# A change to a kernel

A Trainium2 kernel in raw Bass. Each change is traced through the code before it is run; then its result is given, and at the end why.

## The inputs

From the reference program:

~~~python
kernel_name = 'mk_xattn_seq_d4_seqx_r8_3917e2'
~~~

The reference program's inputs, by name, type and shape:

~~~text
x: float32 [2, 512, 128]
ctx_512: float32 [2, 77, 64]
mask_BxSxS_ik0: int32 [2, 512, 512]
mask_Bx1xS2_if1: int32 [2, 1, 77]
L0_xattn_Wq: float32 [128, 128]
L0_xattn_bq: float32 [128]
L0_xattn_Wk: float32 [64, 128]
L0_xattn_bk: float32 [128]
L0_xattn_Wv: float32 [64, 128]
L0_xattn_bv: float32 [128]
L0_xattn_gamma: float32 [128]
L0_xattn_beta: float32 [128]
L1_xattn_Wq: float32 [128, 128]
L1_xattn_bq: float32 [128]
L1_xattn_Wk: float32 [64, 128]
L1_xattn_bk: float32 [128]
L1_xattn_Wv: float32 [64, 128]
L1_xattn_bv: float32 [128]
L1_xattn_Wo: float32 [128, 128]
L1_xattn_bo: float32 [128]
L2_xattn_norm_g: float32 [128]
L2_xattn_norm_b: float32 [128]
L2_xattn_sa_kv: float32 [6, 128, 2048]
L2_xattn_sa_q: float32 [6, 128, 1024]
L2_xattn_sa_ow: float32 [6, 1024, 128]
L2_xattn_sa_ob: float32 [6, 128]
L2_xattn_ca_kv: float32 [6, 64, 2048]
L2_xattn_ca_q: float32 [6, 128, 1024]
L2_xattn_ca_ow: float32 [6, 1024, 128]
L2_xattn_ca_ob: float32 [6, 128]
L2_xattn_ff_w1: float32 [6, 128, 512]
L2_xattn_ff_b1: float32 [6, 512]
L2_xattn_ff_w2: float32 [6, 512, 128]
L2_xattn_ff_b2: float32 [6, 128]
L2_xattn_pre_g: float32 [6, 128]
L2_xattn_pre_b: float32 [6, 128]
L3_xattn_Wq: float32 [128, 128]
L3_xattn_bq: float32 [128]
L3_xattn_Wk: float32 [64, 128]
L3_xattn_bk: float32 [128]
L3_xattn_Wv: float32 [64, 128]
L3_xattn_bv: float32 [128]
L3_xattn_gamma: float32 [128]
L3_xattn_beta: float32 [128]
~~~

## The kernel

This version passes the check below. Parts that the changes do not touch are left out, as marked.

~~~python
from contextlib import ExitStack
import concourse.bass as bass
from concourse import mybir
F32 = mybir.dt.float32
I32 = mybir.dt.int32
ALU = mybir.AluOpType
ACT = mybir.ActivationFunctionType
AX = mybir.AxisListType.X
B, T, E = 2, 512, 128
M, CD = 77, 64
L, H, D, FF = 6, 16, 64, 512
P = 128
NT = B * T // P
TB = T // P
NPAIR = H * D // P
NF = FF // P
KEYS = T - P
BIG = 1.0e30
PAD = 3.0e38
EPS_LATENT, EPS_DEC = 1e-6, 1e-5
RSQRT_SEED = 0x5F3759DF
NEWTON = 3
SLOTS = 4
class Ring:
    def __init__(self, name, order):
        self.name = name
        self.index = {e: i for i, e in enumerate(order)}
        self.total = [(len(order) + 1) // 2, len(order) // 2]
        assert len(self.index) == len(order)
    def bank(self, event):
        return self.index[event] % 2
    def count(self, event):
        return self.index[event] // 2 + 1
    def full(self, event):
        return f"{self.name}_work_full{self.bank(event)}"
    def free(self, event):
        return f"{self.name}_work_free{self.bank(event)}"
    def value(self, event, l):
        return l * self.total[self.bank(event)] + self.count(event)
FOLD = [(k, i) for k in ("tq", "tk", "tv") for i in (0, 1)] + [(k, i) for k in ("m", "n") for i in range(4)]
class Stream:
    def __init__(self, name, wide, cross):
        self.name, self.wide, self.cross = name, wide, cross
        self.groups = H if wide else H // TB
        self.heads = 1 if wide else TB
        self.per_batch = self.groups * TB
        self.chunks = B * self.per_batch
        self.key_base = 0 if wide else KEYS
        self.first = [("G", 0), ("G", 1)]
        self.plan = [[] for _ in range(self.chunks + TB)]
        self.norm = [[] for _ in range(self.chunks + TB + 1)]
        second = self.per_batch
        if cross:
            self.normalise(0, 1, fin=True)
        else:
            self.normalise(0, 1, fin=False)
        self.normalise(second + TB, 0, fin=True)
        for g in range(B * self.groups):
            if g > 1:
                self.plan[TB * g - 7].append(("G", g))
            self.plan[TB * g].append(("V", g))
        if not cross:
            for i, e in enumerate(FOLD):
                self.plan[i].append(e)
        self.ring = Ring(name, self.first + [e for step in self.plan for e in step])
    def normalise(self, at, b, fin):
        if fin:
            self.plan[at].append(("fin", b))
        for k in range(5):
            self.norm[at + fin + k].append((b, k))
        self.plan[at + fin + 5].append(("xn", b))
    def where(self, n):
        g, qt = divmod(n, TB)
        return g, qt, g // self.groups, g % self.groups
SELF_ALL = Stream("self_all", True, False)
SELF_LAST = Stream("self_last", False, False)
CROSS = Stream("cross", False, True)
TOP = Ring("top", FOLD + [("xn", 0)])
FFN = Ring("ffn", [("fin", 1), ("xn", 1)])
vector_empties = {(s.ring.name, e) for s in (SELF_ALL, SELF_LAST, CROSS) for e in s.ring.index
                  if e[0] in ("V", "fin", "n")} | {("ffn", ("fin", 1))}
out_index = {("self_all", 0): 0, ("self_last", 0): 0, ("cross", 1): 1, ("cross", 0): 2, ("ffn", 1): 3}
xn_index = {("top", 0): 0, ("self_all", 1): 1, ("self_last", 1): 1, ("self_all", 0): 2, ("self_last", 0): 2,
            ("cross", 1): 3, ("cross", 0): 4, ("ffn", 1): 5}
SELF_W = 16 * 5
def build(nc, a, out, force_all=False):
    with ExitStack() as ctx:
        def sb(name, shape, dt=F32):
            return ctx.enter_context(nc.sbuf_tensor(name, shape, dt))
        sems = {}
        def sem(name):
            if name not in sems:
                sems[name] = ctx.enter_context(nc.semaphore(name))
            return sems[name]
        ident = sb("ident", [P, P])
        ones = sb("ones", [P, 1])
        X = sb("X", [P, NT, E])
        XN = sb("XN", [P, NT, E])
        XT = sb("XT", [P, B * T])
        ctx_in = sb("ctx_in", [P, B, CD])
        ctxT = sb("ctxT", [P, B, P])
        self_bias = sb("self_bias", [P, NT, T])
        cmask_i = sb("cmask_i", [P, B, M], I32)
        cross_bias = sb("cross_bias", [P, B, P])
        stats = sb("stats", [P, NT, 6])
        mv = sb("mv", [P, NT, 2])
        veps = sb("veps", [P, NT])
# ... lines 108 to 112 left out
        wkT = sb("wkT", [P, NPAIR, E])
        wvT = sb("wvT", [P, NPAIR, E])
        Ms, Mc = sb("Ms", [P, H, E]), sb("Mc", [P, H, E])
        Ns, Nc = sb("Ns", [P, H, E]), sb("Nc", [P, H, E])
        G = sb("G", [P, 2, T])
        V = sb("V", [P, 2, TB, E])
        Sm = sb("Sm", [P, SLOTS, T])
        Pb = sb("Pb", [P, SLOTS, T])
        PT = sb("PT", [P, 2, TB, T])
        mn = sb("mn", [P, SLOTS, TB])
        sums = sb("sums", [P, SLOTS, TB])
        rsum = sb("rsum", [P, SLOTS, TB])
# ... lines 125 to 127 left out
        caq, cakv = sb("caq", [P, H * D]), sb("cakv", [P, 2 * H * D])
# ... lines 129 to 134 left out
        OUTER = ["L0", "L1", "L3"]
# ... lines 136 to 150 left out
        OP = sb("OP", [P, B, T])
# ... lines 152 to 156 left out
        def bank(name):
            return ctx.enter_context(nc.psum_tensor(name, [P, T], F32))
        S_ps = [bank("S0"), bank("S1")]
        T_ps = [bank("T0"), bank("T1")]
        O_ps = [bank("O0"), bank("O1")]
        W_ps = [bank("W0"), bank("W1")]
        def tiles(ap):
            return ap.rearrange("p (t e) -> p t e", e=P)
        def row(v):
            return v.rearrange("(a n) -> a n", a=1).broadcast_to([P, v.shape[0]])
        def col(v):
            return v.rearrange("(p a) -> p a", a=1)
        block = ctx.enter_context(nc.Block())
        @block.sync
        def _(sp):
            sp.dma_start(X[:], a["x"].rearrange("b (t p) e -> p (b t) e", p=P)).then_inc(sem("x_in"), 16)
            for b in range(B):
                sp.dma_start(ctx_in[0:M, b, :], a["ctx_512"][b]).then_inc(sem("ctx_in"), 16)
            for s in OUTER:
                w = f"{s}_xattn_"
                for dst, src in ((wq[s][:], a[w + "Wq"]), (wk[s][:], a[w + "Wk"]), (wv[s][:], a[w + "Wv"]),
                                 (bq[s][:], col(a[w + "bq"])), (bk[s][:], col(a[w + "bk"])),
                                 (bv[s][:], row(a[w + "bv"]))):
                    sp.dma_start(dst, src).then_inc(sem("outer_in" + s), 16)
                if s == "L1":
                    sp.dma_start(wo1[:], a[w + "Wo"]).then_inc(sem("outer_inL1"), 16)
                    sp.dma_start(bo1[:], row(a[w + "bo"])).then_inc(sem("outer_inL1"), 16)
                else:
                    sp.dma_start(gam[s][:], row(a[w + "gamma"])).then_inc(sem("outer_in" + s), 16)
                    sp.dma_start(bet[s][:], row(a[w + "beta"])).then_inc(sem("outer_in" + s), 16)
                if s == "L0":
                    sp.dma_start(self_bias[:].bitcast(I32), a["mask_BxSxS_ik0"].rearrange("b (t p) k -> p (b t) k", p=P))\
                      .then_inc(sem("mask_in"), 16)
                    sp.dma_start(cmask_i[:], a["mask_Bx1xS2_if1"].rearrange("b a m -> a b m").broadcast_to([P, B, M]))\
                      .then_inc(sem("mask_in"), 16)
                    sp.dma_start(norm_g[:], col(a["L2_xattn_norm_g"])).then_inc(sem("norm_in"), 16)
                    sp.dma_start(norm_b[:], col(a["L2_xattn_norm_b"])).then_inc(sem("norm_in"), 16)
            def layer(name, l):
                v = a["L2_xattn_" + name]
                v = v[bass.ds(l, 1)]
                return v.rearrange("a p n -> p (a n)") if len(v.shape) == 3 else v
            def heads(name, l):
                return a["L2_xattn_" + name][bass.ds(l, 1)].rearrange("a (g p) n -> p (a g) n", p=P)
            def load_self(l):
                for dst, src in ((saq[:], layer("sa_q", l)), (sakv[:], layer("sa_kv", l)),
                                 (saow[0:D, :, 0, :], heads("sa_ow", l)[0:D]), (saow[D:P, :, 1, :], heads("sa_ow", l)[D:P]),
                                 (sob[:], layer("sa_ob", l).broadcast_to([P, E]))):
                    sp.dma_start(dst, src).then_inc(sem("self_w"), 16)
            def load_cross(l):
                for dst, src in ((caq[:], layer("ca_q", l)), (cakv[0:CD, :], layer("ca_kv", l)),
                                 (caow[0:D, :, 0, :], heads("ca_ow", l)[0:D]), (caow[D:P, :, 1, :], heads("ca_ow", l)[D:P]),
                                 (cob[:], layer("ca_ob", l).broadcast_to([P, E]))):
                    sp.dma_start(dst, src).then_inc(sem("cross_w"), 16)
            def load_ff(l):
                for dst, src in ((w1[:], layer("ff_w1", l)),
# ... lines 212 to 215 left out
                                 (pre_b[:], layer("pre_b", l).rearrange("a p -> p a"))):
                    sp.dma_start(dst, src, allow_slow_non_contiguous=True).then_inc(sem("ff_w"), 16)
            sp.wait_ge(sem("pads_zero"), 1)
            load_self(0)
            load_cross(0)
            load_ff(0)
            with sp.Fori(0, L - 1) as l:
                sp.wait_ge(sem("out_sum"), 4 * l + 1)
                load_self(l + 1)
                sp.wait_ge(sem("out_sum"), 4 * l + 3)
                load_cross(l + 1)
                sp.wait_ge(sem("ff_done"), l + 1)
                load_ff(l + 1)
            for b in range(B):
                sp.wait_ge(sem("out_ready"), b + 1)
                sp.dma_start(out[b].rearrange("(t p) e -> p t e", p=P), X[:, b * TB:(b + 1) * TB, :])\
                  .then_inc(sem("out_done"), 16)
            sp.wait_ge(sem("out_done"), 32)
        @block.gpsimd
        def _(gp):
            nc.gpsimd.memset(saow[D:P, :, 0, :], 0.0).then_inc(sem("gp_pad"), 1)
            nc.gpsimd.memset(saow[0:D, :, 1, :], 0.0).then_inc(sem("gp_pad"), 1)
            nc.gpsimd.memset(caow[D:P, :, 0, :], 0.0).then_inc(sem("gp_pad"), 1)
            nc.gpsimd.memset(caow[0:D, :, 1, :], 0.0).then_inc(sem("gp_pad"), 1)
            nc.gpsimd.memset(cakv[CD:P, :], 0.0).then_inc(sem("gp_pad"), 1)
            nc.gpsimd.memset(wqT[D:P, :, 0, :], 0.0).then_inc(sem("gp_pad"), 1)
            nc.gpsimd.memset(wqT[0:D, :, 1, :], 0.0).then_inc(sem("gp_pad"), 1)
            gp.wait_ge(sem("gp_pad"), 7)
            nc.gpsimd.memset(ident[:], 0.0).then_inc(sem("gp_zero"), 1)
            nc.gpsimd.memset(ones[:], 1.0).then_inc(sem("gp_zero"), 1)
            nc.gpsimd.memset(ctxT[:], 0.0).then_inc(sem("gp_zero"), 1)
            nc.gpsimd.memset(cross_bias[:], PAD).then_inc(sem("gp_zero"), 1)
            gp.wait_ge(sem("gp_zero"), 4)
            nc.gpsimd.affine_select(out=ident[:], in_=ident[:], compare_op=ALU.not_equal, fill=1.0, base=0,
                                    pattern=[[-1, P]], channel_multiplier=1).then_inc(sem("consts"), 1)
            gp.wait_ge(sem("consts"), 1)
            nc.gpsimd.memset(carrier[:], 0.0).then_inc(sem("pads_zero"), 1)
        @block.tensor
        def _(pe):
            def transposes(src, bank, n, name):
                for t in range(TB):
                    last = nc.tensor.transpose(bank[:, t * P:(t + 1) * P], src[:, n * TB + t, :], ident[:])
                last.then_inc(sem(name), 1)
            def to_features(src, name):
                for b in range(B):
                    pe.wait_ge(sem(name + "_src"), b + 1)
                    transposes(src, T_ps[b], b, name + "_turned")
            def outer_projections(s, full, nb):
                pe.wait_ge(sem("outer_in" + s), 16 * 8)
                for b in range(B):
                    pe.wait_ge(sem(nb + "_xt"), b + 1)
                    nc.tensor.matmul(W_ps[b][:], wq[s][:], XT[:, b * T:(b + 1) * T], start=True, stop=True)\
                      .then_inc(sem(s + "_q"), 1)
                nc.tensor.matmul(S_ps[0][:, 0:B * P], wk[s][:], ctxT[0:CD].rearrange("c b m -> c (b m)"),
                                 start=True, stop=True).then_inc(sem(s + "_k"), 1)
                for b in range(B):
                    last = nc.tensor.matmul(S_ps[1][:, b * P:(b + 1) * P], ctxT[0:CD, b, :], wv[s][:],
                                            start=True, stop=True)
                last.then_inc(sem(s + "_v"), 1)
            def token_softmax(s, nb):
                outer_projections(s, None, nb)
                for b in range(B):
                    pe.wait_ge(sem(s + "_qk_sb"), 3 + 0 * b)
                    nc.tensor.matmul(O_ps[b][0:M, :], kT[:, b, 0:M], qT[:, b * T:(b + 1) * T],
                                     start=True, stop=True).then_inc(sem(s + "_scores"), 1)
                for b in range(B):
                    pe.wait_ge(sem(s + "_weights"), b + 1)
                    pe.wait_ge(sem(s + "_v_sb"), 1)
                    for t in range(TB):
                        last = nc.tensor.matmul(W_ps[b][:, t * P:(t + 1) * P], OP[0:M, b, t * P:(t + 1) * P],
                                                vo[0:M, b, :], start=True, stop=True)
                    last.then_inc(sem(s + "_pred"), 1)
            pe.wait_ge(sem("consts"), 1)
            pe.wait_ge(sem("ctx_in"), 16 * B)
            for b in range(B):
                last = nc.tensor.transpose(S_ps[0][0:CD, b * P:b * P + M], ctx_in[0:M, b, :], ident[0:M, 0:M])
            last.then_inc(sem("ctx_turned"), 1)
            pe.wait_ge(sem("x_in"), 16)
            for b in range(B):
                transposes(X, T_ps[b], b, "A_turned")
            pe.wait_ge(sem("ctx_sb"), 1)
            token_softmax("L0", "A")
            to_features(X, "B")
            outer_projections("L1", None, "B")
# ... lines 300 to 325 left out
            def read(ring, events, l, to_fill=None):
                need = [0, 0]
                for e in events:
                    need[ring.bank(e)] = max(need[ring.bank(e)], ring.count(e))
                if to_fill is not None:
                    k = ring.bank(to_fill)
                    need[k] = max(need[k], ring.count(to_fill) - 1)
                for k in range(2):
                    if need[k]:
                        pe.wait_ge(sem(f"{ring.name}_work_free{k}"), l * ring.total[k] + need[k])
            def pair_tiles(w, i):
                return [(j, w[:, (i * TB + j) * P:(i * TB + j + 1) * P]) for j in range(TB)]
            def work(ring, event, l, q, kv, ow, M, N, st=None):
                what, i = event
                w = W_ps[ring.bank(event)]
                before = []
                if event == ("m", 0):
                    before = [(k, j) for k in ("tq", "tk") for j in range(2)]
                elif event == ("n", 0):
                    before = [("tv", 0), ("tv", 1)]
                elif what == "G" and i == st.groups and not st.cross:
                    before = [("xn", 1)]
                read(ring, before, l, to_fill=event)
                if what in ("tq", "tk", "tv"):
                    src = {"tq": q, "tk": kv, "tv": kv[:, H * D:]}[what]
                    for j, cols in pair_tiles(src, i):
                        last = nc.tensor.transpose(w[:, j * P:(j + 1) * P], cols, ident[:])
                elif what in ("m", "n"):
                    for j in range(2):
                        p = 2 * i + j
                        lhs, rhs = (wkT, wqT) if what == "m" else (wvT, ow)
                        last = nc.tensor.matmul(w[:, j * 2 * E:(j + 1) * 2 * E], lhs[:, p, :],
                                                rhs[:, p, :, :].rearrange("p h e -> p (h e)"), start=True, stop=True)
                elif what == "G":
                    b, g = divmod(i, st.groups)
                    if st.wide:
                        last = nc.tensor.matmul(w[:], M[:, g, :], XT[:, b * T:(b + 1) * T], start=True, stop=True)
                    else:
                        keys = ctxT[:, b, :] if st.cross else XT[:, b * T + KEYS:(b + 1) * T]
                        for j in range(TB):
                            last = nc.tensor.matmul(w[:, j * P:(j + 1) * P], M[:, g * TB + j, :], keys,
                                                    start=True, stop=True)
                elif what == "V":
                    b, g = divmod(i, st.groups)
                    if st.wide:
                        for j in range(TB):
                            last = nc.tensor.matmul(w[:, j * P:(j + 1) * P],
                                                    XT[:, b * T + j * P:b * T + (j + 1) * P], N[:, g, :],
                                                    start=True, stop=True)
                    else:
                        keys = ctxT[:, b, :] if st.cross else XT[:, b * T + KEYS:(b + 1) * T]
                        last = nc.tensor.matmul(w[:], keys, N[:, g * TB:(g + 1) * TB, :].rearrange("p h e -> p (h e)"),
                                                start=True, stop=True)
                elif what == "fin":
                    pe.wait_ge(sem("oT_sb"), l * 2 * B + out_index[ring.name, i] + 1)
                    for t in range(TB):
                        last = nc.tensor.transpose(w[:, t * P:(t + 1) * P], oT[:, i, t * P:(t + 1) * P], ident[:])
                else:
                    pe.wait_ge(sem("xn_ready"), l * 3 * B + xn_index[ring.name, i] + 1)
                    for t in range(TB):
                        last = nc.tensor.transpose(w[:, t * P:(t + 1) * P], XN[:, i * TB + t, :], ident[:])
                last.then_inc(sem(ring.full(event)), 1)
            def all_read(ring, l):
                for k in range(2):
                    pe.wait_ge(sem(f"{ring.name}_work_free{k}"), l * ring.total[k] + ring.total[k])
            def attention(st, l):
                C, ring = st.chunks, st.ring
                M, N = (Mc, Nc) if st.cross else (Ms, Ns)
                def do(event):
                    work(ring, event, l, caq, cakv, caow, M, N, st)
                def scores(n):
                    g, qt, b, _ = st.where(n)
                    if qt == 0:
                        read(ring, [("G", g)] + [("xn", 1)] * (n == st.per_batch), l)
                    if n >= 2:
                        pe.wait_ge(sem(f"{st.name}_masked"), l * C + n - 1)
                    nc.tensor.matmul(S_ps[n % 2][:], XT[:, (b * TB + qt) * P:(b * TB + qt + 1) * P], G[:, g % 2, :],
                                     start=True, stop=True).then_inc(sem(f"{st.name}_scores"), 1)
                def turn(n):
                    pe.wait_ge(sem(f"{st.name}_weights"), l * C + n + 1)
                    if n >= 2:
                        pe.wait_ge(sem(f"{st.name}_turned_sb"), l * C + n - 1)
                    for t in range(TB):
                        last = nc.tensor.transpose(T_ps[n % 2][:, t * P:(t + 1) * P],
                                                   Pb[:, n % SLOTS, t * P:(t + 1) * P], ident[:])
                    last.then_inc(sem(f"{st.name}_turned"), 1)
                def attend(n):
                    g, blk = n // TB - 1, n % TB
                    b, gb = divmod(g, st.groups)
                    if blk == 0:
                        pe.wait_ge(sem(f"{st.name}_turned_sb"), l * C + (g + 1) * TB)
                        read(ring, [("V", g)], l)
                    last_of_batch = gb == st.groups - 1 and blk == TB - 1
                    last = nc.tensor.matmul(O_ps[b][:], V[:, g % 2, blk, :], PT[:, g % 2, blk, :],
                                            start=(gb == 0 and blk == 0), stop=last_of_batch)
                    last.then_inc(sem("out_sum" if last_of_batch else f"{st.name}_attended"), 1)
                for event in st.first:
                    do(event)
                for n in range(SLOTS):
                    scores(n)
                for n in range(C + TB):
                    if n + SLOTS < C:
                        scores(n + SLOTS)
                    if n >= TB:
                        attend(n)
                    if n < C:
                        turn(n)
                    for event in st.plan[n]:
                        do(event)
                all_read(ring, l)
# ... lines 436 to 438 left out
            with pe.Fori(0, L) as l:
                pe.wait_ge(sem("self_w"), SELF_W * l + SELF_W)
                for event in TOP.index:
                    work(TOP, event, l, saq, sakv, saow, Ms, Ns)
                all_read(TOP, l)
                pe.wait_ge(sem("cross_w"), SELF_W * l + SELF_W)
                with pe.If(general > 0):
                    attention(SELF_ALL, l)
                with pe.Else():
# ... lines 448 to 450 left out
                def hidden(b, f):
                    i = b * NF + f
                    if i >= 2:
                        pe.wait_ge(sem("hidden_sb"), l * B * NF + i - 1)
                    nc.tensor.matmul(S_ps[i % 2][:], w1[:, f * P:(f + 1) * P], XT[:, b * T:(b + 1) * T],
                                     start=True, stop=True).then_inc(sem("hidden"), 1)
                def ff_out(b):
                    pe.wait_ge(sem("hidden_sb"), l * B * NF + (b + 1) * NF)
                    for t in range(TB):
                        for f in range(NF):
                            last = nc.tensor.matmul(T_ps[b][:, t * P:(t + 1) * P], hT[:, b, f, t * P:(t + 1) * P],
                                                    w2[:, f, :], start=(f == 0), stop=(f == NF - 1))
                    last.then_inc(sem("ff_out"), 1)
# ... lines 464 to 476 left out
        def _(act):
            def features(name, bias=None):
                for b in range(B):
                    act.wait_ge(sem(name + "_turned"), b + 1)
                    nc.scalar.activation(XT[:, b * T:(b + 1) * T], T_ps[b][:], ACT.Copy).then_inc(sem(name + "_xt"), 1)
# ... lines 482 to 490 left out
            act.wait_ge(sem("ctx_turned"), 1)
            act.wait_ge(sem("consts"), 1)
            nc.scalar.activation(ctxT[0:CD, :, 0:M], S_ps[0][0:CD, 0:B * P].rearrange("c (b m) -> c b m", b=B)[:, :, 0:M],
                                 ACT.Copy).then_inc(sem("ctx_sb"), 1)
            def token_softmax(s):
                outer_evacuations(s)
                for b in range(B):
                    act.wait_ge(sem(s + "_max"), b + 1)
                    nc.scalar.activation(OP[0:M, b, :], O_ps[b][0:M, :], ACT.Exp, bias=onmx[0:M, b:b + 1],
                                         scale=float(E) ** -0.5, accum_out=osum[0:M, b:b + 1])\
                      .then_inc(sem(s + "_exp"), 1)
# ... lines 502 to 516 left out
            for b in range(B):
                act.wait_ge(sem("L1_att"), b + 1)
                nc.scalar.activation(oT[:, b, :], S_ps[b][:], ACT.Copy).then_inc(sem("L1_att_sb"), 1)
            def work(ring, event, l, M, N):
                what, i = event
                if (ring.name, event) in vector_empties:
                    return
                w = W_ps[ring.bank(event)]
                act.wait_ge(sem(ring.full(event)), ring.value(event, l))
                rows = slice(i * TB, (i + 1) * TB)
                if what == "tq":
                    for h, half in enumerate((slice(0, D), slice(D, P))):
                        last = nc.scalar.activation(wqT[half, rows, h, :], tiles(w[half, :]), ACT.Copy,
                                                    scale=-float(D) ** -0.5)
                elif what in ("tk", "tv"):
                    last = nc.scalar.activation((wkT if what == "tk" else wvT)[:, rows, :], tiles(w[:]), ACT.Copy)
                elif what in ("m", "n"):
                    last = nc.scalar.activation((M if what == "m" else N)[:, rows, :], tiles(w[:]), ACT.Copy)
                elif what == "G":
                    last = nc.scalar.activation(G[:, i % 2, :], w[:], ACT.Copy)
                else:
                    g, bb = affine[ring.name, i]
                    last = nc.scalar.activation(XT[:, i * T:(i + 1) * T], w[:], ACT.Identity, bias=bb[:], scale=g[:])
                last.then_inc(sem(ring.free(event)), 1)
            def attention(st, l):
                C, ring = st.chunks, st.ring
                def exponentials(n):
                    act.wait_ge(sem(f"{st.name}_masked"), l * C + n + 1)
                    if n >= SLOTS:
                        act.wait_ge(sem(f"{st.name}_turned"), l * C + n - SLOTS + 1)
                    s = n % SLOTS
                    w = T if st.wide else P
                    for t in range(T // w):
                        last = nc.scalar.activation(Pb[:, s, t * w:(t + 1) * w], Sm[:, s, t * w:(t + 1) * w], ACT.Exp,
                                                    bias=mn[:, s, t:t + 1], scale=-1.0, accum_out=sums[:, s, t:t + 1])
                    last.then_inc(sem(f"{st.name}_exp"), 1)
                def evacuate_turned(n):
                    gr, qt, _, _ = st.where(n)
                    act.wait_ge(sem(f"{st.name}_turned"), l * C + n + 1)
                    if gr >= 2 and qt == 0:
                        k = TB * (gr - 1)
                        if k > st.per_batch:
                            k -= 1
                        elif k == st.per_batch:
                            act.wait_ge(sem("out_sum"), l * 2 * B + (2 if st.cross else 0) + 1)
                            k -= 1
                        act.wait_ge(sem(f"{st.name}_attended"), l * (C - B) + k)
                    nc.scalar.activation(PT[:, gr % 2, :, qt * P:(qt + 1) * P], tiles(T_ps[n % 2][:]), ACT.Copy)\
                      .then_inc(sem(f"{st.name}_turned_sb"), 1)
                for event in st.first:
                    work(ring, event, l, Mc, Nc)
                exponentials(0)
                exponentials(1)
                for n in range(C + TB + 1):
                    if n + 2 < C:
                        exponentials(n + 2)
                    if n > 0:
                        for event in st.plan[n - 1]:
                            work(ring, event, l, Mc, Nc)
                    if n < C:
                        evacuate_turned(n)
                    if (n + 1 - TB) % st.per_batch == 0 and TB <= n < C + TB:
                        b = (n + 1 - TB) // st.per_batch - 1
                        act.wait_ge(sem("out_sum"), l * 2 * B + (2 if st.cross else 0) + b + 1)
                        nc.scalar.activation(oT[:, b, :], O_ps[b][:], ACT.Copy).then_inc(sem("oT_sb"), 1)
# ... lines 582 to 596 left out
                def relu(b):
                    for f in range(NF):
                        i = b * NF + f
                        act.wait_ge(sem("hidden"), l * B * NF + i + 1)
                        nc.scalar.activation(hT[:, b, f, :], S_ps[i % 2][:], ACT.Relu, bias=b1[:, f:f + 1])\
                          .then_inc(sem("hidden_sb"), 1)
# ... lines 603 to 608 left out
        def _(dve):
# ... lines 610 to 642 left out
            def layer_norm(dst, eps):
                for step in range(4):
                    normalise(step, slice(0, NT), dst, eps)
            def outer_v(s):
                dve.wait_ge(sem("outer_in" + s), 16 * 8)
                dve.wait_ge(sem(s + "_v"), 1)
                for b in range(B):
                    last = nc.vector.tensor_tensor(vo[:, b, :], S_ps[1][:, b * P:(b + 1) * P], bv[s][:], ALU.add)
                last.then_inc(sem(s + "_v_sb"), 1)
            def token_softmax(s):
                outer_v(s)
                for b in range(B):
                    dve.wait_ge(sem(s + "_scores"), b + 1)
                    nc.vector.reduce_max(omax[0:M, b:b + 1], O_ps[b][0:M, :], AX)
                    dve.drain()
                    nc.vector.tensor_scalar(onmx[0:M, b:b + 1], omax[0:M, b:b + 1], -float(E) ** -0.5, None,
                                            ALU.mult).then_inc(sem(s + "_max"), 1)
                for b in range(B):
                    dve.wait_ge(sem(s + "_exp"), b + 1)
                    nc.vector.reciprocal(orec[0:M, b:b + 1], osum[0:M, b:b + 1])
                    dve.drain()
                    nc.vector.tensor_scalar(OP[0:M, b, :], OP[0:M, b, :], orec[0:M, b:b + 1], None, ALU.mult)\
                      .then_inc(sem(s + "_weights"), 1)
                for b in range(B):
                    dve.wait_ge(sem(s + "_pred"), b + 1)
                    rows = X[:, b * TB:(b + 1) * TB, :]
                    nc.vector.tensor_tensor(rows, tiles(W_ps[b][:]), rows, ALU.add)
                layer_norm(X, EPS_LATENT)
                dve.drain()
                for b in range(B):
                    rows = X[:, b * TB:(b + 1) * TB, :]
                    g = gam[s][:].unsqueeze(1).broadcast_to([P, TB, E])
                    nc.vector.tensor_tensor(rows, rows, g, ALU.mult)
                    dve.drain()
                    g = bet[s][:].unsqueeze(1).broadcast_to([P, TB, E])
                    nc.vector.tensor_tensor(rows, rows, g, ALU.add)\
                      .then_inc(sem("B_src" if s == "L0" else "out_ready"), 1)
            dve.wait_ge(sem("mask_in"), 32)
            nc.vector.tensor_scalar(self_bias[:], self_bias[:].bitcast(I32), 0, BIG, ALU.is_equal, ALU.mult)
            dve.wait_ge(sem("consts"), 1)
            nc.vector.tensor_scalar(cross_bias[:, :, 0:M], cmask_i[:], 0, BIG, ALU.is_equal, ALU.mult)
            dve.drain()
            nc.vector.tensor_reduce(bad[:, :, 0], self_bias[:, :, 0:KEYS], AX, ALU.min)
            nc.vector.tensor_reduce(bad[:, :, 1], self_bias[:, :, KEYS:T], AX, ALU.min)
# ... lines 687 to 722 left out
            def prepare(b, step, bias):
                ts = slice(b * TB, (b + 1) * TB)
                if step < 4:
                    normalise(step, ts, XN, EPS_DEC, "xn_ready")
                else:
                    dve.drain()
                    nc.vector.tensor_tensor(X[:, ts, :], X[:, ts, :], bias[:].unsqueeze(1).broadcast_to([P, TB, E]),
                                            ALU.add)
            def work(ring, event, l, N):
                what, i = event
                if (ring.name, event) not in vector_empties:
                    return
                w = W_ps[ring.bank(event)]
                dve.wait_ge(sem(ring.full(event)), ring.value(event, l))
                if what == "n":
                    last = nc.vector.tensor_copy(N[:, i * TB:(i + 1) * TB, :], tiles(w[:]))
                elif what == "V":
                    last = nc.vector.tensor_copy(V[:, i % 2, :, :], tiles(w[:]))
                else:
                    rows = X[:, i * TB:(i + 1) * TB, :]
                    last = nc.vector.tensor_tensor(rows, tiles(w[:]), rows, ALU.add)
                last.then_inc(sem(ring.free(event)), 1)
            def attention(st, l, bias):
                C, ring = st.chunks, st.ring
                def masked(n):
                    g, qt, b, _ = st.where(n)
                    s = n % SLOTS
                    w = T if st.wide else P
                    dve.wait_ge(sem(f"{st.name}_scores"), l * C + n + 1)
                    nc.vector.memset(carrier[:, s:s + 1], 0.0)
                    for t in range(T // w):
                        cols = slice(t * w, (t + 1) * w)
                        row_bias = cross_bias[:, b, :] if st.cross else self_bias[:, b * TB + qt, st.key_base:T]
                        last = nc.vector.tensor_tensor_reduce(out=Sm[:, s, cols], in0=S_ps[n % 2][:, cols], in1=row_bias,
                                                              scale=1.0, scalar=3.4e38, op0=ALU.add, op1=ALU.min,
                                                              accum_out=mn[:, s, t:t + 1])
                    last.then_inc(sem(f"{st.name}_masked"), 1)
                def reciprocals(n):
                    k = 1 if st.wide else TB
                    dve.wait_ge(sem(f"{st.name}_exp"), l * C + n + 1)
                    nc.vector.reciprocal(rsum[:, n % SLOTS, 0:k], sums[:, n % SLOTS, 0:k]).then_inc(sem(f"{st.name}_rsum"), 1)
                def weights(n):
                    s = n % SLOTS
                    dve.wait_ge(sem(f"{st.name}_rsum"), l * C + n + 1)
                    if st.wide:
                        last = nc.vector.tensor_scalar(Pb[:, s, :], Pb[:, s, :], rsum[:, s, 0:1], None, ALU.mult)
                    else:
                        last = nc.vector.tensor_tensor(tiles(Pb[:, s, :]), tiles(Pb[:, s, :]),
                                                       rsum[:, s, :].unsqueeze(2).broadcast_to([P, TB, P]), ALU.mult)
                    last.then_inc(sem(f"{st.name}_weights"), 1)
                for n in range(SLOTS - 1):
                    masked(n)
                for n in range(C + TB + 1):
                    if n + SLOTS - 1 < C:
                        masked(n + SLOTS - 1)
                    if n < C:
                        reciprocals(n)
                        weights(n)
                    if n > 0:
                        for event in st.plan[n - 1]:
                            work(ring, event, l, Nc)
                    for b, step in st.norm[n]:
                        prepare(b, step, bias(b))
# ... lines 786 to 788 left out
            with dve.Fori(0, L) as l:
                for step in range(4):
                    prepare(0, step, sob)
                dve.wait_ge(sem("self_w"), SELF_W * l + SELF_W)
                dve.wait_ge(sem("cross_w"), SELF_W * l + SELF_W)
                nc.vector.memset(carrier[:, SLOTS:SLOTS + 1], 0.0)
                prepare(0, 4, sob)
                with dve.If(general > 0):
# ... lines 797 to 813 left out
_OUT_SHAPE = (2, 512, 128)
def kernel(**inputs):
# ... lines 816 to 821 left out
    for name, value in inputs.items():
        v = _np.ascontiguousarray(value)
        arrays[f"in_{name}"] = v
        args[name] = nc.dram_tensor(f"in_{name}", v.shape, _mybir.dt.from_np(v.dtype), kind="ExternalInput").ap()
    out = nc.dram_tensor("out_x", _OUT_SHAPE, _mybir.dt.float32, kind="ExternalOutput").ap()
# ... lines 827 to 830 left out
~~~

## The check

Each version is built for the chip and then run in the instruction-level simulator with its race detector on. The run must end, and the outputs must be finite and agree with the reference within bounds. A version can fail by a data race, a semaphore race, a deadlock, NaN or inf, wrong values, a read of memory that it has not written, or a refusal by the build. The simulator fills memory that was never written with NaN and refuses most reads of bytes that still belong to an earlier tile. The race detector takes semaphore waits and drains, with what follows from them, as order. Queue order serves between TensorE's matmuls and transposes, except in the row-tile case below; on another engine it does not order a compute instruction's write after an earlier compute instruction's read, whatever the distance. It also counts as data races, when nothing orders them, two engines on one PSUM bank and 32-partition quadrant, reads included; two matmuls from different row tiles of one tiling mode into one bank and quadrant; and two Pool instructions in which different Q7 cores both read or both write the same 16 partitions, the cores being counted from each operand's start partition. A wait on an engine's compute instruction covers its earlier compute instructions. Most reads of SBUF or PSUM bytes last written under another tensor's name are refused, padding included.

## Change 1, to the kernel above

~~~diff
--- before.py
+++ after.py
@@ -16,11 +16,15 @@
 NF = FF // P
 KEYS = T - P
 BIG = 1.0e30
-PAD = 3.0e38
 EPS_LATENT, EPS_DEC = 1e-6, 1e-5
 RSQRT_SEED = 0x5F3759DF
 NEWTON = 3
 SLOTS = 4
+GM = 96
+CBLK = 3
+CW = -(-TB * M // CBLK)
+CSTART = [j * CW for j in range(CBLK)] + [TB * M]
+assert all(j * M <= CSTART[j] < (j + 1) * M < CSTART[j + 1] <= (j + 2) * M for j in range(CBLK))
 class Ring:
     def __init__(self, name, order):
         self.name = name
@@ -46,6 +50,11 @@
         self.per_batch = self.groups * TB
         self.chunks = B * self.per_batch
         self.key_base = 0 if wide else KEYS
+        self.keys = T if wide else M if cross else P
+        self.columns = self.heads * self.keys
+        self.starts = CSTART if cross else [k * P for k in range(TB + 1)]
+        self.blocks = len(self.starts) - 1
+        self.rows = self.starts[1]
         self.first = [("G", 0), ("G", 1)]
         self.plan = [[] for _ in range(self.chunks + TB)]
         self.norm = [[] for _ in range(self.chunks + TB + 1)]
@@ -82,7 +91,7 @@
 out_index = {("self_all", 0): 0, ("self_last", 0): 0, ("cross", 1): 1, ("cross", 0): 2, ("ffn", 1): 3}
 xn_index = {("top", 0): 0, ("self_all", 1): 1, ("self_last", 1): 1, ("self_all", 0): 2, ("self_last", 0): 2,
             ("cross", 1): 3, ("cross", 0): 4, ("ffn", 1): 5}
-SELF_W = 16 * 5
+SELF_W, CROSS_W = 16 * 5, 16 * 6
 def build(nc, a, out, force_all=False):
     with ExitStack() as ctx:
         def sb(name, shape, dt=F32):
@@ -97,11 +106,12 @@
         X = sb("X", [P, NT, E])
         XN = sb("XN", [P, NT, E])
         XT = sb("XT", [P, B * T])
-        ctx_in = sb("ctx_in", [P, B, CD])
+        ctx_in = sb("ctx_in", [P, B, 2, CD])
         ctxT = sb("ctxT", [P, B, P])
+        ctxV = sb("ctxV", [P, B, CBLK, CW])
         self_bias = sb("self_bias", [P, NT, T])
         cmask_i = sb("cmask_i", [P, B, M], I32)
-        cross_bias = sb("cross_bias", [P, B, P])
+        cross_bias = sb("cross_bias", [P, B, M])
         stats = sb("stats", [P, NT, 6])
         mv = sb("mv", [P, NT, 2])
         veps = sb("veps", [P, NT])
@@ -113,7 +123,8 @@
         wkT = sb("wkT", [P, NPAIR, E])
         wvT = sb("wvT", [P, NPAIR, E])
         Ms, Mc = sb("Ms", [P, H, E]), sb("Mc", [P, H, E])
-        Ns, Nc = sb("Ns", [P, H, E]), sb("Nc", [P, H, E])
+        Ns = sb("Ns", [P, H, E])
+        Nc = sb("Nc", [P, H // TB, CBLK, E])
         G = sb("G", [P, 2, T])
         V = sb("V", [P, 2, TB, E])
         Sm = sb("Sm", [P, SLOTS, T])
@@ -164,6 +175,8 @@
             return ap.rearrange("p (t e) -> p t e", e=P)
         def row(v):
             return v.rearrange("(a n) -> a n", a=1).broadcast_to([P, v.shape[0]])
+        def by_key(ap, st):
+            return ap[:, 0:st.columns].rearrange("p (h k) -> p h k", k=st.keys)
         def col(v):
             return v.rearrange("(p a) -> p a", a=1)
         block = ctx.enter_context(nc.Block())
@@ -171,7 +184,8 @@
         def _(sp):
             sp.dma_start(X[:], a["x"].rearrange("b (t p) e -> p (b t) e", p=P)).then_inc(sem("x_in"), 16)
             for b in range(B):
-                sp.dma_start(ctx_in[0:M, b, :], a["ctx_512"][b]).then_inc(sem("ctx_in"), 16)
+                for twice in range(2):
+                    sp.dma_start(ctx_in[0:M, b, twice, :], a["ctx_512"][b]).then_inc(sem("ctx_in"), 16)
             for s in OUTER:
                 w = f"{s}_xattn_"
                 for dst, src in ((wq[s][:], a[w + "Wq"]), (wk[s][:], a[w + "Wk"]), (wv[s][:], a[w + "Wv"]),
@@ -204,6 +218,7 @@
                     sp.dma_start(dst, src).then_inc(sem("self_w"), 16)
             def load_cross(l):
                 for dst, src in ((caq[:], layer("ca_q", l)), (cakv[0:CD, :], layer("ca_kv", l)),
+                                 (cakv[CD:P, :], layer("ca_kv", l)),
                                  (caow[0:D, :, 0, :], heads("ca_ow", l)[0:D]), (caow[D:P, :, 1, :], heads("ca_ow", l)[D:P]),
                                  (cob[:], layer("ca_ob", l).broadcast_to([P, E]))):
                     sp.dma_start(dst, src).then_inc(sem("cross_w"), 16)
@@ -237,14 +252,13 @@
             nc.gpsimd.memset(saow[0:D, :, 1, :], 0.0).then_inc(sem("gp_pad"), 1)
             nc.gpsimd.memset(caow[D:P, :, 0, :], 0.0).then_inc(sem("gp_pad"), 1)
             nc.gpsimd.memset(caow[0:D, :, 1, :], 0.0).then_inc(sem("gp_pad"), 1)
-            nc.gpsimd.memset(cakv[CD:P, :], 0.0).then_inc(sem("gp_pad"), 1)
             nc.gpsimd.memset(wqT[D:P, :, 0, :], 0.0).then_inc(sem("gp_pad"), 1)
             nc.gpsimd.memset(wqT[0:D, :, 1, :], 0.0).then_inc(sem("gp_pad"), 1)
-            gp.wait_ge(sem("gp_pad"), 7)
+            gp.wait_ge(sem("gp_pad"), 6)
             nc.gpsimd.memset(ident[:], 0.0).then_inc(sem("gp_zero"), 1)
             nc.gpsimd.memset(ones[:], 1.0).then_inc(sem("gp_zero"), 1)
             nc.gpsimd.memset(ctxT[:], 0.0).then_inc(sem("gp_zero"), 1)
-            nc.gpsimd.memset(cross_bias[:], PAD).then_inc(sem("gp_zero"), 1)
+            nc.gpsimd.memset(ctxV[:], 0.0).then_inc(sem("gp_zero"), 1)
             gp.wait_ge(sem("gp_zero"), 4)
             nc.gpsimd.affine_select(out=ident[:], in_=ident[:], compare_op=ALU.not_equal, fill=1.0, base=0,
                                     pattern=[[-1, P]], channel_multiplier=1).then_inc(sem("consts"), 1)
@@ -286,14 +300,15 @@
                                                 vo[0:M, b, :], start=True, stop=True)
                     last.then_inc(sem(s + "_pred"), 1)
             pe.wait_ge(sem("consts"), 1)
-            pe.wait_ge(sem("ctx_in"), 16 * B)
-            for b in range(B):
-                last = nc.tensor.transpose(S_ps[0][0:CD, b * P:b * P + M], ctx_in[0:M, b, :], ident[0:M, 0:M])
+            pe.wait_ge(sem("ctx_in"), 16 * 2 * B)
+            for b in range(B):
+                last = nc.tensor.transpose(S_ps[0][:, b * P:b * P + M], ctx_in[0:M, b, :, :].rearrange("m a c -> m (a c)"),
+                                           ident[0:M, 0:M])
             last.then_inc(sem("ctx_turned"), 1)
             pe.wait_ge(sem("x_in"), 16)
             for b in range(B):
                 transposes(X, T_ps[b], b, "A_turned")
-            pe.wait_ge(sem("ctx_sb"), 1)
+            pe.wait_ge(sem("ctx_sb"), 2)
             token_softmax("L0", "A")
             to_features(X, "B")
             outer_projections("L1", None, "B")
@@ -361,9 +376,9 @@
                     if st.wide:
                         last = nc.tensor.matmul(w[:], M[:, g, :], XT[:, b * T:(b + 1) * T], start=True, stop=True)
                     else:
-                        keys = ctxT[:, b, :] if st.cross else XT[:, b * T + KEYS:(b + 1) * T]
+                        keys = ctxT[:, b, 0:GM] if st.cross else XT[:, b * T + KEYS:(b + 1) * T]
                         for j in range(TB):
-                            last = nc.tensor.matmul(w[:, j * P:(j + 1) * P], M[:, g * TB + j, :], keys,
+                            last = nc.tensor.matmul(w[:, j * P:j * P + keys.shape[1]], M[:, g * TB + j, :], keys,
                                                     start=True, stop=True)
                 elif what == "V":
                     b, g = divmod(i, st.groups)
@@ -372,8 +387,12 @@
                             last = nc.tensor.matmul(w[:, j * P:(j + 1) * P],
                                                     XT[:, b * T + j * P:b * T + (j + 1) * P], N[:, g, :],
                                                     start=True, stop=True)
+                    elif st.cross:
+                        for j in range(CBLK):
+                            last = nc.tensor.matmul(w[0:CW, j * P:(j + 1) * P], ctxV[:, b, j, :], N[:, g, j, :],
+                                                    start=True, stop=True)
                     else:
-                        keys = ctxT[:, b, :] if st.cross else XT[:, b * T + KEYS:(b + 1) * T]
+                        keys = XT[:, b * T + KEYS:(b + 1) * T]
                         last = nc.tensor.matmul(w[:], keys, N[:, g * TB:(g + 1) * TB, :].rearrange("p h e -> p (h e)"),
                                                 start=True, stop=True)
                 elif what == "fin":
@@ -399,24 +418,28 @@
                         read(ring, [("G", g)] + [("xn", 1)] * (n == st.per_batch), l)
                     if n >= 2:
                         pe.wait_ge(sem(f"{st.name}_masked"), l * C + n - 1)
-                    nc.tensor.matmul(S_ps[n % 2][:], XT[:, (b * TB + qt) * P:(b * TB + qt + 1) * P], G[:, g % 2, :],
-                                     start=True, stop=True).then_inc(sem(f"{st.name}_scores"), 1)
+                    nc.tensor.matmul(S_ps[n % 2][:, 0:st.columns], XT[:, (b * TB + qt) * P:(b * TB + qt + 1) * P],
+                                     G[:, g % 2, 0:st.columns], start=True, stop=True).then_inc(sem(f"{st.name}_scores"), 1)
                 def turn(n):
                     pe.wait_ge(sem(f"{st.name}_weights"), l * C + n + 1)
                     if n >= 2:
                         pe.wait_ge(sem(f"{st.name}_turned_sb"), l * C + n - 1)
-                    for t in range(TB):
-                        last = nc.tensor.transpose(T_ps[n % 2][:, t * P:(t + 1) * P],
-                                                   Pb[:, n % SLOTS, t * P:(t + 1) * P], ident[:])
+                    for t in range(st.blocks):
+                        k0, k1 = st.starts[t:t + 2]
+                        last = nc.tensor.transpose(T_ps[n % 2][0:k1 - k0, t * P:(t + 1) * P],
+                                                   Pb[:, n % SLOTS, k0:k1], ident[:])
                     last.then_inc(sem(f"{st.name}_turned"), 1)
                 def attend(n):
                     g, blk = n // TB - 1, n % TB
                     b, gb = divmod(g, st.groups)
+                    if blk >= st.blocks:
+                        return
+                    k = st.starts[blk + 1] - st.starts[blk]
                     if blk == 0:
                         pe.wait_ge(sem(f"{st.name}_turned_sb"), l * C + (g + 1) * TB)
                         read(ring, [("V", g)], l)
-                    last_of_batch = gb == st.groups - 1 and blk == TB - 1
-                    last = nc.tensor.matmul(O_ps[b][:], V[:, g % 2, blk, :], PT[:, g % 2, blk, :],
+                    last_of_batch = gb == st.groups - 1 and blk == st.blocks - 1
+                    last = nc.tensor.matmul(O_ps[b][:], V[0:k, g % 2, blk, :], PT[0:k, g % 2, blk, :],
                                             start=(gb == 0 and blk == 0), stop=last_of_batch)
                     last.then_inc(sem("out_sum" if last_of_batch else f"{st.name}_attended"), 1)
                 for event in st.first:
@@ -441,7 +464,7 @@
                 for event in TOP.index:
                     work(TOP, event, l, saq, sakv, saow, Ms, Ns)
                 all_read(TOP, l)
-                pe.wait_ge(sem("cross_w"), SELF_W * l + SELF_W)
+                pe.wait_ge(sem("cross_w"), CROSS_W * l + CROSS_W)
                 with pe.If(general > 0):
                     attention(SELF_ALL, l)
                 with pe.Else():
@@ -532,6 +555,8 @@
                     last = nc.scalar.activation((wkT if what == "tk" else wvT)[:, rows, :], tiles(w[:]), ACT.Copy)
                 elif what in ("m", "n"):
                     last = nc.scalar.activation((M if what == "m" else N)[:, rows, :], tiles(w[:]), ACT.Copy)
+                elif what == "G" and ring is CROSS.ring:
+                    last = nc.scalar.activation(by_key(G[:, i % 2, :], CROSS), tiles(w[:])[:, :, 0:CROSS.keys], ACT.Copy)
                 elif what == "G":
                     last = nc.scalar.activation(G[:, i % 2, :], w[:], ACT.Copy)
                 else:
@@ -545,8 +570,8 @@
                     if n >= SLOTS:
                         act.wait_ge(sem(f"{st.name}_turned"), l * C + n - SLOTS + 1)
                     s = n % SLOTS
-                    w = T if st.wide else P
-                    for t in range(T // w):
+                    w = st.keys
+                    for t in range(st.heads):
                         last = nc.scalar.activation(Pb[:, s, t * w:(t + 1) * w], Sm[:, s, t * w:(t + 1) * w], ACT.Exp,
                                                     bias=mn[:, s, t:t + 1], scale=-1.0, accum_out=sums[:, s, t:t + 1])
                     last.then_inc(sem(f"{st.name}_exp"), 1)
@@ -554,14 +579,15 @@
                     gr, qt, _, _ = st.where(n)
                     act.wait_ge(sem(f"{st.name}_turned"), l * C + n + 1)
                     if gr >= 2 and qt == 0:
-                        k = TB * (gr - 1)
-                        if k > st.per_batch:
+                        k = st.blocks * (gr - 1)
+                        if gr - 1 > st.groups:
                             k -= 1
-                        elif k == st.per_batch:
+                        elif gr - 1 == st.groups:
                             act.wait_ge(sem("out_sum"), l * 2 * B + (2 if st.cross else 0) + 1)
                             k -= 1
-                        act.wait_ge(sem(f"{st.name}_attended"), l * (C - B) + k)
-                    nc.scalar.activation(PT[:, gr % 2, :, qt * P:(qt + 1) * P], tiles(T_ps[n % 2][:]), ACT.Copy)\
+                        act.wait_ge(sem(f"{st.name}_attended"), l * (st.blocks * st.groups * B - B) + k)
+                    nc.scalar.activation(PT[0:st.rows, gr % 2, 0:st.blocks, qt * P:(qt + 1) * P],
+                                         tiles(T_ps[n % 2][0:st.rows, 0:st.blocks * P]), ACT.Copy)\
                       .then_inc(sem(f"{st.name}_turned_sb"), 1)
                 for event in st.first:
                     work(ring, event, l, Mc, Nc)
@@ -677,10 +703,19 @@
                     g = bet[s][:].unsqueeze(1).broadcast_to([P, TB, E])
                     nc.vector.tensor_tensor(rows, rows, g, ALU.add)\
                       .then_inc(sem("B_src" if s == "L0" else "out_ready"), 1)
+            dve.wait_ge(sem("consts"), 1)
+            dve.wait_ge(sem("ctx_turned"), 1)
+            turned = S_ps[0][:, 0:B * P].rearrange("c (b m) -> c b m", b=B)
+            for j in range(CBLK):
+                cut = (j + 1) * M - CSTART[j]
+                skip = M - cut
+                end = CSTART[j + 1] - CSTART[j]
+                nc.vector.tensor_copy(ctxV[0:CD, :, j, 0:cut], turned[0:CD, :, skip:M])
+                last = nc.vector.tensor_copy(ctxV[CD:P, :, j, cut:end], turned[CD:P, :, 0:end - cut])
+            last.then_inc(sem("ctx_sb"), 1)
             dve.wait_ge(sem("mask_in"), 32)
             nc.vector.tensor_scalar(self_bias[:], self_bias[:].bitcast(I32), 0, BIG, ALU.is_equal, ALU.mult)
-            dve.wait_ge(sem("consts"), 1)
-            nc.vector.tensor_scalar(cross_bias[:, :, 0:M], cmask_i[:], 0, BIG, ALU.is_equal, ALU.mult)
+            nc.vector.tensor_scalar(cross_bias[:], cmask_i[:], 0, BIG, ALU.is_equal, ALU.mult)
             dve.drain()
             nc.vector.tensor_reduce(bad[:, :, 0], self_bias[:, :, 0:KEYS], AX, ALU.min)
             nc.vector.tensor_reduce(bad[:, :, 1], self_bias[:, :, KEYS:T], AX, ALU.min)
@@ -734,7 +769,12 @@
                     return
                 w = W_ps[ring.bank(event)]
                 dve.wait_ge(sem(ring.full(event)), ring.value(event, l))
-                if what == "n":
+                if what == "n" and N is Nc:
+                    nc.vector.tensor_copy(N[0:CD, i, :, :], tiles(w[0:CD, :])[:, 0:CBLK, :])
+                    last = nc.vector.tensor_copy(N[CD:P, i, :, :], tiles(w[CD:P, :])[:, 1:TB, :])
+                elif what == "V" and ring is CROSS.ring:
+                    last = nc.vector.tensor_copy(V[0:CW, i % 2, 0:CBLK, :], tiles(w[0:CW, 0:CBLK * P]))
+                elif what == "n":
                     last = nc.vector.tensor_copy(N[:, i * TB:(i + 1) * TB, :], tiles(w[:]))
                 elif what == "V":
                     last = nc.vector.tensor_copy(V[:, i % 2, :, :], tiles(w[:]))
@@ -747,10 +787,10 @@
                 def masked(n):
                     g, qt, b, _ = st.where(n)
                     s = n % SLOTS
-                    w = T if st.wide else P
+                    w = st.keys
                     dve.wait_ge(sem(f"{st.name}_scores"), l * C + n + 1)
                     nc.vector.memset(carrier[:, s:s + 1], 0.0)
-                    for t in range(T // w):
+                    for t in range(st.heads):
                         cols = slice(t * w, (t + 1) * w)
                         row_bias = cross_bias[:, b, :] if st.cross else self_bias[:, b * TB + qt, st.key_base:T]
                         last = nc.vector.tensor_tensor_reduce(out=Sm[:, s, cols], in0=S_ps[n % 2][:, cols], in1=row_bias,
@@ -767,8 +807,9 @@
                     if st.wide:
                         last = nc.vector.tensor_scalar(Pb[:, s, :], Pb[:, s, :], rsum[:, s, 0:1], None, ALU.mult)
                     else:
-                        last = nc.vector.tensor_tensor(tiles(Pb[:, s, :]), tiles(Pb[:, s, :]),
-                                                       rsum[:, s, :].unsqueeze(2).broadcast_to([P, TB, P]), ALU.mult)
+                        rows = by_key(Pb[:, s, :], st)
+                        last = nc.vector.tensor_tensor(rows, rows, rsum[:, s, :].unsqueeze(2).broadcast_to([P, TB, st.keys]),
+                                                       ALU.mult)
                     last.then_inc(sem(f"{st.name}_weights"), 1)
                 for n in range(SLOTS - 1):
                     masked(n)
@@ -790,7 +831,7 @@
                 for step in range(4):
                     prepare(0, step, sob)
                 dve.wait_ge(sem("self_w"), SELF_W * l + SELF_W)
-                dve.wait_ge(sem("cross_w"), SELF_W * l + SELF_W)
+                dve.wait_ge(sem("cross_w"), CROSS_W * l + CROSS_W)
                 nc.vector.memset(carrier[:, SLOTS:SLOTS + 1], 0.0)
                 prepare(0, 4, sob)
                 with dve.If(general > 0):
~~~

### Trace

1. Hunks in order.
- Constants: `PAD` goes; `GM`, `CBLK`, `CW`, `CSTART` arrive with an assert.
- `Stream`: `keys`, `columns`, `starts`, `blocks`, `rows`.
- `CROSS_W` = 96.
- Buffers: `ctx_in` doubled, `ctxV` new, `cross_bias` narrowed to 77, `Nc` reshaped.
- `by_key` view; duplicate DMAs into `ctx_in` and `cakv[CD:P]`.
- Pool: the `cakv` memset goes, `gp_pad` target 6, `ctxV` zeroed in place of `cross_bias`.
- PE set-up: transposes fill 128 partitions of `S_ps[0]`; `ctx_in` wait 64; `ctx_sb` wait 2.
- PE cross work: G with 96 columns, V in three blocks, `scores`, `turn`, `attend` by block; the `cross_w` wait.
- ACT: cross G copy, exponentials by head, `evacuate_turned` counts and ranges.
- DVE: a set-up block that reads `S_ps[0]` and writes `ctxV`; cross copies of n and V; `masked`, `weights`; the `cross_w` wait.

2. Constants. 4*77 = 308 columns over 3 blocks gives `CW` = 103 and `CSTART` = [0, 103, 206, 308]. The assert reads 0<=0<77<103<=154, then 77<=103<154<206<=231, then 154<=206<231<308<=308, all true. Cross gets `columns` 308, `blocks` 3, `rows` 103. Self streams get 512 columns, 4 blocks and 128 rows, so their paths keep their extents.

3. Semaphore totals at set-up. Do the new constants match the increments? `ctx_in` gets four DMAs, 64, and PE waits for `16 * 2 * B` = 64. `load_cross` now has caq, two cakv, two caow, cob: six DMAs, 96 per layer, equal to `CROSS_W`, and both waiters changed. Six `gp_pad` memsets remain (two saow, two caow, two wqT) for the wait of 6. `gp_zero` still has four. `ctx_sb` gets one increment from ACT and one from DVE, and PE waits for the sum 2, which only both together meet. Counts agree.

4. Set-up contents of `ctxV`. For j=0: `cut` 77, `skip` 0, `end` 103; the upper half takes keys 0:26. For j=1: `cut` 51, `skip` 26, `end` 103, upper keys 0:52. For j=2: `cut` 25, `skip` 52, `end` 102, upper keys 0:77. So block j holds the tail of head j in partitions 0:64 and the start of head j+1 in 64:128. Column 102 of block 2 stays zero from the Pool memset, which `consts` covers because Pool waits for `gp_zero` 4 before the `affine_select`. The transposes write `S_ps[0][:, b*P:b*P+M]`, 128 by 77, so every byte read is written.

5. Who else touches bank S0 then? ACT runs `act.wait_ge(sem("ctx_turned"), 1)`, `act.wait_ge(sem("consts"), 1)`, then an activation that reads `S_ps[0][0:CD, 0:B * P]`. DVE now runs `dve.wait_ge(sem("consts"), 1)`, `dve.wait_ge(sem("ctx_turned"), 1)`, then `tensor_copy(ctxV[0:CD, :, j, 0:cut], turned[0:CD, :, skip:M])` with `turned` taken from the same `S_ps[0]`. Both are released by the same single `ctx_turned` increment. Both read partitions 0 to 63, quadrants 0 and 1, of one bank.

6. Does anything order the two readers? ACT's only new relation is its own `ctx_sb` increment. It cannot be waiting on DVE's, since its printed waits just before the activation are `ctx_turned` and `consts`. DVE's three loop trips have no wait on `ctx_sb`, which is the only signal attached to the ACT read. PE's `ctx_sb` wait of 2 orders later matmuls into S0 after both, but not the readers against each other. The Trainium skill's PSUM page says that ScalarE and VectorE on one bank and quadrant at once raise `PSUM_COLLISION`, read against read included, with wrong data for the readers. The check counts that as a data race. This suspicion stays open as a real fault: the three copies of partitions 0:64 are each unordered with the ACT read, while those of 64:128 use quadrants 2 and 3 and are clear of it.

7. Could unprinted lines before these close it? ACT lines 482 to 490 and DVE lines 610 to 642 are partly left out (`outer_evacuations`, `normalise`), and the diff does not touch them. A wait that placed DVE after ACT's read would have to use something ACT signals after it, and nothing in the printed DVE set-up does so. No claim is made about the unseen text.

8. Cross weights. `cakv` rows 64:128 now repeat rows 0:64, so `Mc` rows repeat too. G contracts 128 rows against `ctxT`, whose rows 64:128 are zero, so G is unchanged. G columns: block j writes j*128 to j*128+96; `by_key` copies 77 of each into 308 packed columns, all written. The n event i gives heads 4i..4i+3 in 512 columns; the copy puts heads 0..2 in the lower and 1..3 in the upper partitions of `N[:, i]`, matching step 4. Lower and upper together contract against `ctxV[:, b, j, :]` to give each key row its own head.

9. Turn and attend in cross. `turn` writes 103, 103 and 102 rows. ACT reads `T_ps[n % 2][0:103, 0:384]`; row 102 of block 2 holds older bytes of the same tensor, written by the self stream's earlier full-width `turn` into both T banks. It lands in `PT` row 102, which `attend` skips with k=102. V copies `w[0:103, 0:384]`, all just written by the three matmuls.

10. Counts in cross: groups 4, three attends per group, 24 per layer, two of them going to `out_sum`, leaving 22 = 3*4*2-2. At gr=2, k=3. At gr=5, gr-1=4 equals `groups`, so it waits for `out_sum` and k=11. At gr=7, k=18-1=17. Each names the last attend of group gr-2. For self streams `st.blocks` is 4 and the formulas reduce to the earlier ones.

11. Softmax: `masked` and exponentials use four slices of 77 within 308 columns, and `scores` writes exactly 308. `cross_bias` is written in all 77 columns by DVE before `dve.drain()`. The reciprocal broadcast is [128, 4, 77] in `weights`, equal to its view.

12. Weighing: arithmetic, extents and semaphore counts close. The one fault is the ACT read and DVE read of S0, quadrants 0 and 1, both released by `ctx_turned`, with no order on any schedule. The forecast is a data race by PSUM bank conflict in the set-up, before any layer runs.

Verdict before the run: it fails with a data race (chance of passing: 4 in 100).

### Result

The version failed with a data race.

~~~text
PsumBankConflict: PSUM bank conflict (core 0): Activation READ(S0) and the earlier DVE READ(S0) both use PSUM bank 0, partitions 0-31, and nothing orders them: the earlier instruction is DVE instruction #5 and engine Activation is only synchronized with DVE instructions through #0.
Prior Instruction I-5768 : DVE TensorCopy out=[dt.float32@ctxV_set+206:[[618, 64], [309, 2], [1, 25]]] in=[dt.float32@S0_set+52:[[512, 64], [128, 2], [1, 25]]] 
Current Instruction I-3561 : ACT Activation wait:S[consts]>=1 out=[dt.float32@ctxT_set:[[256, 64], [128, 2], [1, 77]]] in=[dt.float32@S0_set:[[512, 64], [128, 2], [1, 77]], 0, 1, 0] func=ActivationFunctionType.Copy  update:S[ctx_sb]++1
~~~

## Trying a fix

Steps 5 and 6 found this fault. I-3561 is the ACT read of `S0` into `ctxT`. I-5768 is the lower DVE copy for j=2: offset 52 is `skip`, width 25 is `cut`, and 206 is `2 * CW`. DVE must wait for ACT's `ctx_sb` increment.

~~~diff
--- before.py
+++ after.py
@@ -706,4 +706,5 @@
             dve.wait_ge(sem("consts"), 1)
             dve.wait_ge(sem("ctx_turned"), 1)
+            dve.wait_ge(sem("ctx_sb"), 1)
             turned = S_ps[0][:, 0:B * P].rearrange("c (b m) -> c b m", b=B)
             for j in range(CBLK):
~~~

DVE's own `ctx_sb` increment follows the new wait, so a count of 1 can only come from ACT's finished read; all six copies then follow it. PE still needs 2. No cycle appears, since ACT's printed waits before that read need only PE and Pool. The main risk is a second fault in the cross path, hidden so far by this early stop, although its counts and extents close. Chance of passing: 88 in 100.

The patched version passed the check.

The pass confirms that waiting for ACT's `ctx_sb` increment cures the fault, and that the block and column counts of the cross path satisfy the simulator; the patched version was not run on a chip. The new wait gives up the overlap of ACT's read with all six DVE copies, including the upper copies, which read other quadrants and could have stayed ahead of it. The printed set-up shows no other place to mend.

## Why change 1 failed

The deciding rule, in both the check and the Trainium skill's PSUM page, is that two engines may not use one bank and quadrant together, reads included. Before the change the printed set-up has ACT alone reading S0 here, so waiting for the producer was enough.

By that page, overlapping ScalarE and VectorE reads mostly return wrong data, so on a chip the kernel's data would likely be wrong when the two overlap; not run there.

The trace in hindsight. Steps 5 and 6 decided it.

Step 6 has a false phrase: "ACT's only new relation is its own `ctx_sb` increment". That increment stood in the kernel before the change; the change gives ACT no new relation there. The conclusion is unaffected.

Step 7 calls ACT lines 482 to 490 and DVE lines 610 to 642 partly left out; they are left out whole. Its doubt about them is settled by the message, which says that nothing orders the two reads. The counts recomputed in steps 2, 3, 4 and 10 hold, and the patched version, which keeps those lines, passed.

To carry over. When a change lets a second engine read a PSUM bank in a 32-partition quadrant that another engine already reads, check that one reader waits for the other's completion and not only for the producer's, since two reads of one bank and quadrant conflict.
